# Up-projection weight staging two experts ahead, and a new order for the softmax exponentials, block flush and second layernorm transpose inside the MoE step

A Trainium2 kernel in raw Bass, reviewed for correctness before it was run.

## The reference

~~~python
import numpy as np
import jax
import jax.numpy as jnp
def _softmax(x, axis=-1):
    return jax.nn.softmax(x, axis=axis)
def _gelu(x):
    return jax.nn.gelu(x, approximate=True)
def _silu(x):
    return jax.nn.silu(x)
def _sigmoid(x):
    return jax.nn.sigmoid(x)
def _layernorm(x, axis=-1, eps=1e-05):
    m = jnp.mean(x, axis=axis, keepdims=True)
    v = jnp.var(x, axis=axis, keepdims=True)
    return (x - m) / jnp.sqrt(v + eps)
def _scatter_add(tgt, idx, src, axis=0):
    return tgt.at[idx].add(src)
def _segment_sum(src, seg, n):
    return jax.ops.segment_sum(src, seg, n)
kernel_name = 'mk_flamingo_gated_d1_seqx_r4_0a0707'
def setup_inputs(seed: int=0):
    np.random.seed(seed)
    _w = jnp.asarray
    def _rec_inputs():
        import jax
        import jax.numpy as jnp
        _rk = jax.random.key(seed)
        x = 7.22e-05 + 1 * jax.random.normal(jax.random.fold_in(_rk, 1), (4, 1024, 256), jnp.float32)
        _lenS = 1024 - jax.random.randint(jax.random.fold_in(_rk, 7), (4,), 0, max(1, 1024 // 4) + 1, jnp.int32)
        _lenS2 = 154 - jax.random.randint(jax.random.fold_in(_rk, 8), (4,), 0, max(1, 154 // 4) + 1, jnp.int32)
        _ctx_768P = jax.random.normal(jax.random.fold_in(_rk, 11), (4, 16, 192), jnp.float32)
        _ctx_768c = jax.random.dirichlet(jax.random.fold_in(_rk, 511), 0.3 * jnp.ones((16,), jnp.float32), (4, 154))
        _ctx_768t = jnp.einsum('bsk,bkd->bsd', _ctx_768c, _ctx_768P)
        _ctx_768t = _ctx_768t * jax.lax.rsqrt(jnp.mean(jnp.square(_ctx_768t)) + 1e-12) * 0.953939
        ctx_768 = -0.000191848 + 0.999787 * (_ctx_768t + 0.3 * jax.random.normal(jax.random.fold_in(_rk, 611), (4, 154, 192), jnp.float32))
        _validS = jnp.arange(1024)[None, :] < _lenS[:, None]
        _validS2 = jnp.arange(154)[None, :] < _lenS2[:, None]
        _causal = jnp.tril(jnp.ones((1024, 1024), dtype=bool))
        mask_BxS2_bk0 = jnp.logical_not(jnp.broadcast_to(_validS2[:, :], (4, 154)))
        _g = jax.random.normal(jax.random.fold_in(_rk, 9001), (2, 1), jnp.float32)
        _g = jnp.sign(_g) * jnp.maximum(jnp.abs(_g), 1.0) + (_g == 0) * 1.0
        g_xattn = _g[0]
        g_ffn = _g[1]
        return (x, ctx_768, mask_BxS2_bk0, g_xattn, g_ffn)
    x, ctx_768, mask_BxS2_bk0, g_xattn, g_ffn = _rec_inputs()
    def _L0_xattn_setup():
        import jax, jax.numpy as jnp
        import numpy as np
        HEADS = 8
        DIM_HEAD = 64
        QUERY_DIM = 256
        CONTEXT_DIM = 192
        INNER = HEADS * DIM_HEAD
        key = jax.random.key(seed)
        ks = jax.random.split(key, 8)
        b, n, j = (4, 512, 512)
        x = jax.random.normal(ks[0], (b, n, QUERY_DIM), dtype=jnp.float32)
        context = jax.random.normal(ks[1], (b, j, CONTEXT_DIM), dtype=jnp.float32)
        mask = jax.random.randint(ks[2], (b, j), 0, 2).astype(jnp.bool_)
        W_q = jax.random.normal(ks[3], (QUERY_DIM, INNER), dtype=jnp.float32) / np.sqrt(QUERY_DIM)
        W_k = jax.random.normal(ks[4], (CONTEXT_DIM, INNER), dtype=jnp.float32) / np.sqrt(CONTEXT_DIM)
        W_v = jax.random.normal(ks[5], (CONTEXT_DIM, INNER), dtype=jnp.float32) / np.sqrt(CONTEXT_DIM)
        W_o = jax.random.normal(ks[6], (INNER, QUERY_DIM), dtype=jnp.float32) / np.sqrt(INNER)
        b_o = jax.random.normal(ks[7], (QUERY_DIM,), dtype=jnp.float32) * 0.01
        return {'x': x, 'context': context, 'mask': mask, 'W_q': W_q, 'W_k': W_k, 'W_v': W_v, 'W_o': W_o, 'b_o': b_o}
    _L0_xattn_all = _L0_xattn_setup()
    _L0_xattn_in = {k: v for k, v in _L0_xattn_all.items() if k in ('W_q', 'W_k', 'W_v', 'W_o', 'b_o')}
    del _L0_xattn_all
    def _L0_ffn_setup():
        import jax, jax.numpy as jnp
        import numpy as np
        HIDDEN = 256
        MOE_INTER = 128
        SHARED_INTER = 512
        N_EXPERTS = 32
        TOP_K = 6
        N_GROUP = 8
        TOPK_GROUP = 4
        ROUTED_SCALE = 2.5
        def _relu2(x):
            return jnp.square(jax.nn.relu(x))
        def _router(x, gate_w, e_bias):
            T = x.shape[0]
            logits = x.astype(jnp.float32) @ gate_w.astype(jnp.float32).T
            scores = jax.nn.sigmoid(logits)
            sc = scores + e_bias[None, :]
            g = sc.reshape(T, N_GROUP, N_EXPERTS // N_GROUP)
            group_scores = jax.lax.top_k(g, 2)[0].sum(-1)
            group_idx = jax.lax.top_k(group_scores, TOPK_GROUP)[1]
            group_mask = jnp.zeros_like(group_scores).at[jnp.arange(T)[:, None], group_idx].set(1.0)
            score_mask = jnp.repeat(group_mask, N_EXPERTS // N_GROUP, axis=1)
            masked = jnp.where(score_mask > 0, sc, 0.0)
            topk_idx = jax.lax.stop_gradient(jax.lax.top_k(masked, TOP_K)[1])
            topk_w = jnp.take_along_axis(scores, topk_idx, axis=1)
            topk_w = topk_w / (topk_w.sum(-1, keepdims=True) + 1e-20)
            topk_w = topk_w * ROUTED_SCALE
            return (topk_idx, topk_w)
        if __name__ == '__main__':
            out = reference(**setup_inputs())
            print(out.shape, out.dtype)
        key = jax.random.key(seed)
        ks = jax.random.split(key, 6)
        s = 0.02
        return {'hidden_states': jax.random.normal(ks[0], (2, 256, HIDDEN), jnp.float32), 'gate_w': jax.random.normal(ks[1], (N_EXPERTS, HIDDEN), jnp.float32) * s, 'e_bias': jnp.zeros((N_EXPERTS,), jnp.float32), 'up_w': jax.random.normal(ks[2], (N_EXPERTS, MOE_INTER, HIDDEN), jnp.float32) * s, 'down_w': jax.random.normal(ks[3], (N_EXPERTS, HIDDEN, MOE_INTER), jnp.float32) * s, 'shared_up_w': jax.random.normal(ks[4], (SHARED_INTER, HIDDEN), jnp.float32) * s, 'shared_down_w': jax.random.normal(ks[5], (HIDDEN, SHARED_INTER), jnp.float32) * s}
    _L0_ffn_all = _L0_ffn_setup()
    _L0_ffn_in = {k: v for k, v in _L0_ffn_all.items() if k in ('gate_w', 'e_bias', 'up_w', 'down_w', 'shared_up_w', 'shared_down_w')}
    del _L0_ffn_all
    return {'x': x, 'ctx_768': ctx_768, 'mask_BxS2_bk0': mask_BxS2_bk0, 'g_xattn': g_xattn, 'g_ffn': g_ffn, 'L0_xattn_W_q': _L0_xattn_in['W_q'], 'L0_xattn_W_k': _L0_xattn_in['W_k'], 'L0_xattn_W_v': _L0_xattn_in['W_v'], 'L0_xattn_W_o': _L0_xattn_in['W_o'], 'L0_xattn_b_o': _L0_xattn_in['b_o'], 'L0_ffn_gate_w': _L0_ffn_in['gate_w'], 'L0_ffn_e_bias': _L0_ffn_in['e_bias'], 'L0_ffn_up_w': _L0_ffn_in['up_w'], 'L0_ffn_down_w': _L0_ffn_in['down_w'], 'L0_ffn_shared_up_w': _L0_ffn_in['shared_up_w'], 'L0_ffn_shared_down_w': _L0_ffn_in['shared_down_w']}
def reference(x, ctx_768, mask_BxS2_bk0, g_xattn, g_ffn, L0_xattn_W_q, L0_xattn_W_k, L0_xattn_W_v, L0_xattn_W_o, L0_xattn_b_o, L0_ffn_gate_w, L0_ffn_e_bias, L0_ffn_up_w, L0_ffn_down_w, L0_ffn_shared_up_w, L0_ffn_shared_down_w):
    import jax
    import jax.numpy as jnp
    def _L0_xattn_ref(x, context, mask, W_q, W_k, W_v, W_o, b_o):
        import jax, jax.numpy as jnp
        import numpy as np
        HEADS = 8
        DIM_HEAD = 64
        QUERY_DIM = 256
        CONTEXT_DIM = 192
        INNER = HEADS * DIM_HEAD
        b, n, _ = x.shape
        j = context.shape[1]
        scale = DIM_HEAD ** (-0.5)
        q = (x @ W_q).reshape(b, n, HEADS, DIM_HEAD)
        k = (context @ W_k).reshape(b, j, HEADS, DIM_HEAD)
        v = (context @ W_v).reshape(b, j, HEADS, DIM_HEAD)
        sim = jnp.einsum('bihd,bjhd->bhij', q, k) * scale
        max_neg = -jnp.finfo(sim.dtype).max
        sim = jnp.where(mask[:, None, None, :], sim, max_neg)
        attn = jax.nn.softmax(sim, axis=-1)
        out = jnp.einsum('bhij,bjhd->bihd', attn, v).reshape(b, n, INNER)
        return out @ W_o + b_o
    def _L0_ffn_ref(hidden_states, gate_w, e_bias, up_w, down_w, shared_up_w, shared_down_w):
        import jax, jax.numpy as jnp
        import numpy as np
        HIDDEN = 256
        MOE_INTER = 128
        SHARED_INTER = 512
        N_EXPERTS = 32
        TOP_K = 6
        N_GROUP = 8
        TOPK_GROUP = 4
        ROUTED_SCALE = 2.5
        def _relu2(x):
            return jnp.square(jax.nn.relu(x))
        def _router(x, gate_w, e_bias):
            T = x.shape[0]
            logits = x.astype(jnp.float32) @ gate_w.astype(jnp.float32).T
            scores = jax.nn.sigmoid(logits)
            sc = scores + e_bias[None, :]
            g = sc.reshape(T, N_GROUP, N_EXPERTS // N_GROUP)
            group_scores = jax.lax.top_k(g, 2)[0].sum(-1)
            group_idx = jax.lax.top_k(group_scores, TOPK_GROUP)[1]
            group_mask = jnp.zeros_like(group_scores).at[jnp.arange(T)[:, None], group_idx].set(1.0)
            score_mask = jnp.repeat(group_mask, N_EXPERTS // N_GROUP, axis=1)
            masked = jnp.where(score_mask > 0, sc, 0.0)
            topk_idx = jax.lax.stop_gradient(jax.lax.top_k(masked, TOP_K)[1])
            topk_w = jnp.take_along_axis(scores, topk_idx, axis=1)
            topk_w = topk_w / (topk_w.sum(-1, keepdims=True) + 1e-20)
            topk_w = topk_w * ROUTED_SCALE
            return (topk_idx, topk_w)
        if __name__ == '__main__':
            out = reference(**setup_inputs())
            print(out.shape, out.dtype)
        B, S, H = hidden_states.shape
        x = hidden_states.reshape(-1, H)
        T = x.shape[0]
        topk_idx, topk_w = _router(x, gate_w, e_bias)
        combine = jnp.zeros((T, N_EXPERTS), topk_w.dtype).at[jnp.arange(T)[:, None], topk_idx].add(topk_w)
        h = _relu2(jnp.einsum('th,eih->tei', x, up_w))
        h = h * combine[:, :, None]
        moe_out = jnp.einsum('tei,ehi->th', h, down_w)
        shared = _relu2(x @ shared_up_w.T) @ shared_down_w.T
        return (moe_out + shared).reshape(B, S, H)
    x = x + jnp.tanh(g_xattn[0]) * _L0_xattn_ref(_layernorm(x, axis=-1), ctx_768, mask_BxS2_bk0, L0_xattn_W_q, L0_xattn_W_k, L0_xattn_W_v, L0_xattn_W_o, L0_xattn_b_o)
    x = x + jnp.tanh(g_ffn[0]) * _L0_ffn_ref(_layernorm(x, axis=-1), L0_ffn_gate_w, L0_ffn_e_bias, L0_ffn_up_w, L0_ffn_down_w, L0_ffn_shared_up_w, L0_ffn_shared_down_w)
    return x
_drawn_inputs = setup_inputs
def setup_inputs(seed=0):
    import zlib
    import numpy as np
    out = dict(_drawn_inputs(seed))
    spreads = {'L0_ffn_e_bias': (0.0, 0.374)}
    factors = {'L0_xattn_b_o': 8.0, 'L0_ffn_gate_w': 3.297, 'L0_ffn_up_w': 2.71}
    for name, (base, spread) in spreads.items():
        noise = np.random.default_rng([zlib.crc32(name.encode()), seed]).standard_normal(out[name].shape)
        drawn = base * np.exp(spread * noise) if base else spread * noise
        out[name] = jnp.asarray(drawn.astype(out[name].dtype))
    for name, factor in factors.items():
        out[name] = (out[name] * factor).astype(out[name].dtype)
    return out
~~~

## The kernel before

This version passed the check below.

Parts that the change does not touch are left out, as marked.

~~~python
from contextlib import ExitStack
import concourse.bass as bass
from concourse import mybir
F32 = mybir.dt.float32
F32R = mybir.dt.float32r
BF16 = mybir.dt.bfloat16
I32 = mybir.dt.int32
U32 = mybir.dt.uint32
U8 = mybir.dt.uint8
ALU = mybir.AluOpType
ACT = mybir.ActivationFunctionType
AX_X = mybir.AxisListType.X
P = 128
EPS = 1e-5
BIG = 3.0e38
RSQRT_MAGIC = 1597463007.0
ROUTED_SCALE = 2.5
def flamingo_block(nc, x, ctx_t, mask, g_xattn, g_ffn, w_qt, w_k, w_v, w_o, b_o, gate_t, e_bias,
                   w_moe, eye, iota, out):
    n_tok, D = x.shape
    NB, CD, J = ctx_t.shape
    INNER = w_qt.shape[0]
    DH = 64
    NH = INNER // DH
    SCALE = float(DH) ** -0.5
    KC = D // P
    MC = INNER // P
    NE = e_bias.shape[0]
    NG, GE, TOPG, TOPK = 8, NE // 8, 4, 6
    NX = w_moe.shape[1]
    NS = NX - NE
    EW = KC * P
    BT = 512
    TB = BT // P
    N_BLK = n_tok // BT
    XT = NX // TB
    BLK_B = n_tok // NB // BT
    BANK_H = (3, 3, 2)
    HJ = NH * J
    NCH = -(-HJ // P)
    AV = [(m, c) for m in range(MC) for c in range(NCH)
          if c * P < (2 * m + 2) * J and (c + 1) * P > 2 * m * J]
    WIN = P + 2 * J + P
    MAP_A, MAP_U = KC * HJ, NCH * D
    MAPS = 2 * MAP_A + 2 * MAP_U
    MAP_BANKS = (4, 5, 6, 7, 0, 1, 2, 3, 4, 5, 6)
    NMB = len(MAP_BANKS)
    RING = 3
# ... lines 49 to 52 left out
    comb_dram = nc.dram_tensor("combine_weights", [NX, n_tok], F32, kind="Internal").ap()
    maps_dram = nc.dram_tensor("context_maps", [NB - 1, P, MAPS], F32, kind="Internal").ap()
    with ExitStack() as ctx:
        def sb(name, shape, dt):
            return ctx.enter_context(nc.sbuf_tensor(name, shape, dt))
        def sem(name):
            return ctx.enter_context(nc.semaphore(name))
        ps = ctx.enter_context(nc.psum_tensor("ps", [P, 8, 512], F32))
# ... lines 61 to 89 left out
        x1t_lo = sb("x1t_lo", [P, EW], F32R)
        prob = sb("prob", [P, NCH * P], F32)
        pt_hi = sb("pt_hi", [P, NCH * P], F32R)
        pt_lo = sb("pt_lo", [P, NCH * P], F32R)
        nmax = sb("nmax", [P, NH], F32)
        psum_exp = sb("psum_exp", [P, NH], F32)
        rsum = sb("rsum", [P, NH], F32)
        ln_s = sb("ln_s", [P, 16], F32)
# ... lines 98 to 127 left out
        raw_c = x1[:, :, :, :].rearrange("p a t d -> p (a t d)")
        ctx_raw = prob[:, 0:NB * 2 * J].rearrange("p (b c j) -> p b c j", b=NB, c=2)
        flat_hi = act_hi[:, :, :].rearrange("p a b -> p (a b)")
        flat_lo = act_lo[:, :, :].rearrange("p a b -> p (a b)")
# ... lines 132 to 160 left out
        s_s = sem("scores_psum")
        s_nm = sem("max_ready")
        s_p = sem("exp_ready")
        s_pn = sem("prob_ready")
        s_pt = sem("prob_t_psum")
# ... lines 166 to 175 left out
        s_cd = sem("combine_stored")
        s_wu = sem("up_staged")
        s_wd = sem("down_staged")
        s_cb = [sem(f"combine_row_{i}") for i in range(RING)]
        s_up = sem("hidden_psum")
        s_sq = sem("squared")
        s_g = sem("weighted_hidden")
# ... lines 183 to 195 left out
        def map_columns(n):
            if n < 6:
                return n // 3 * HJ + sum(BANK_H[:n % 3]) * J, BANK_H[n % 3] * J
            return 2 * MAP_A + (n - 6) * 2 * D, 2 * D
        @block.sync
        def _(sp):
# ... lines 202 to 235 left out
            with sp.Fori(0, 3) as i:
                sp.dma_start(w_raw[:, bass.ds(i * (NX // 3), NX // 3), :], w_moe[:, bass.ds(i * (NX // 3), NX // 3), :]).then_inc(s_wm, 16)
            sp.wait_ge(s_xn[0], 1)
            load_x(1)
# ... lines 240 to 242 left out
            def store_combine(T):
                sp.wait_ge(s_cts, T + 2)
                sp.wait_ge(s_cd, 16 * T + 16)
                sp.dma_start(comb_dram[NS:NX, bass.ds(T * P, P)], comb_t[:]).then_inc(s_cd, 16)
            def load_row(B, t, k, first):
                X = NX * B + XT * t + k
# ... lines 249 to 251 left out
                sp.dma_start(comb_b[:, k % RING, :],
                             comb_dram[XT * t + k, bass.ds(B * BT, BT)].partition_broadcast(P)
                             ).then_inc(s_cb[k % RING], 16)
            def store_block(B):
# ... lines 256 to 261 left out
            def tile_step(B, t, first, flush, tail, main, head):
                T = TB * (B + 1) + t
                if head:
                    load_x(T + 1)
                for k in range(XT):
                    load_row(B, t, k, first)
                    if first and k == NS - 1:
                        store_combine(T - 1)
                    if tail and not first and k == 6:
                        store_combine(T - 1)
                    if flush and k == 5:
                        store_block(B - 1)
                    if flush and k == 6:
                        free_residual(B - 1)
            with sp.Fori(1, TB) as t:
                load_x(t + 1)
                store_combine(t - 1)
            def next_context(B):
                i = sp.snap(B // BLK_B) if not isinstance(B, int) else B // BLK_B
                sp.wait_ge(s_o, TB * B + 2 * TB)
                load_context(i)
            def moe_block(B, first_block, attend, go_on, load=False):
                tile_step(B, 0, True, not first_block, True, attend, attend)
                if go_on or not attend:
                    with sp.Fori(1, TB) as t:
                        tile_step(B, t, False, False, attend, attend, attend)
                else:
                    with sp.Fori(1, TB - 1) as t:
                        tile_step(B, t, False, False, True, True, True)
                    tile_step(B, TB - 1, False, False, True, True, False)
                if load:
                    next_context(B)
            moe_block(0, True, True, True, True)
            with sp.Fori(0, N_BLK // 2 - 2) as i:
                moe_block(2 * i + 1, False, True, True)
                moe_block(2 * i + 2, False, True, True, True)
            moe_block(N_BLK - 3, False, True, True)
            moe_block(N_BLK - 2, False, True, False)
            moe_block(N_BLK - 1, False, False, False)
            store_block(N_BLK - 1)
            sp.wait_ge(s_st, 16 * N_BLK)
        @block.gpsimd
        def _(pool):
            nc.gpsimd.memset(w_cols[:, kv_0:kv_0 + 2 * HJ + 2 * MC * WIN], 0.0)
            pool.drain()
            nc.gpsimd.memset(ones[:], 1.0).then_inc(s_kz, 1)
            pool.drain()
            pool.wait_ge(s_wm, 16 * 3)
            def stage(X, e, k, first_col, hi, lo, s_free, s_lo):
                raw = w_raw[:, bass.ds(e, 1), first_col:first_col + EW].rearrange("p a n -> p (a n)")
                r = k % RING
                pool.wait_ge(s_free, X + 1)
                nc.gpsimd.tensor_tensor(hi[:, r, :], raw, ones[:].broadcast_to([P, EW]), ALU.mult)
                pool.drain()
                nc.gpsimd.tensor_tensor(lo[:, r, :], raw, hi[:, r, :].bitcast(F32), ALU.subtract).then_inc(s_lo, 1)
            with pool.Fori(0, N_BLK) as B:
                with pool.Fori(0, TB) as t:
                    for k in range(XT):
                        X = NX * B + XT * t + k
                        stage(X, XT * t + k, k, 0, wu_hi, wu_lo, s_up, s_wu)
                        stage(X, XT * t + k, k, EW, wd_hi, wd_lo, s_dn, s_wd)
        @block.scalar
        def _(act):
            act.wait_ge(s_const, 16 * 8)
            nc.scalar.activation(tanh_g[:], gates[:], ACT.Tanh).then_inc(s_tanh, 1)
            def context(b, place):
                for src_0, dst in ((0, k_hi), (2, v_hi)):
                    act.wait_ge(s_kvp, 2 * b + 3 + src_0 // 2)
                    for m in range(MC):
                        src = ps[:, src_0 + m // 3, (m % 3) * J:(m % 3 + 1) * J]
                        for i in range(2):
                            r = slice(i * DH, (i + 1) * DH)
                            o = k_hi[r, 2 * m + i, :] if dst is k_hi else v_hi[r, m, P + i * J:P + (i + 1) * J]
                            ins = nc.scalar.activation(o, src[r, :], ACT.Copy)
                        if m >= 2:
                            ins.then_inc(s_kvh, 1)
                act.wait_ge(s_ms, 16 * b + 16)
                for n, bank in enumerate(MAP_BANKS):
                    at, size = map_columns(n)
                    act.wait_ge(s_mp, NMB * b + n + 1)
                    nc.scalar.activation(place[:, at:at + size], ps[:, bank, 0:size], ACT.Copy).then_inc(s_mh, 1)
            act.wait_ge(s_kz, 1)
            with act.Fori(0, NB // 2) as i:
                context(2 * i, staged)
                context(2 * i + 1, maps)
            act.sem_inc(s_cts, 1)
            def normed_t(T, ln):
                act.wait_ge(s_xt[ln], T + 1)
                if ln == 0:
                    nc.scalar.activation(x1t_hi[:], att[:, 0, 0:EW], ACT.Copy).then_inc(s_xth, 1)
                else:
                    dst = x2t_hi[:, bass.ds(T // TB % 2, 1), :, bass.ds(T % TB * P, P)].rearrange("p a c n -> p (a c) n")
                    nc.scalar.activation(dst, att[:, 2, 0:EW].rearrange("p (c n) -> p c n", c=KC), ACT.Copy)
                    nc.scalar.activation(x2t_f[:], att[:, 2, 0:EW], ACT.Copy).then_inc(s_x2f, 1)
            def exps(T):
                h = 0
                for bank, nh in enumerate(BANK_H):
                    act.wait_ge(s_nm, 3 * T + bank + 1)
                    for i in range(nh):
                        ins = nc.scalar.activation(prob[:, h * J:(h + 1) * J], att[:, bank, i * J:(i + 1) * J], ACT.Exp,
                                                   bias=nmax[:, h:h + 1], scale=SCALE, accum_out=psum_exp[:, h:h + 1])
                        h += 1
                    ins.then_inc(s_p, 1)
            def prob_t(T):
                for bank in range(3):
                    n = min(4, NCH - 4 * bank) * P
                    act.wait_ge(s_pt, 3 * T + bank + 1)
                    nc.scalar.activation(pt_hi[:, 512 * bank:512 * bank + n], att[:, bank, 0:n], ACT.Copy).then_inc(s_pth, 1)
            def logits_exp(T):
                act.wait_ge(s_l, T + 1)
                nc.scalar.activation(exp_l[:], att[:, 2, 320:320 + NE], ACT.Exp, scale=-1.0).then_inc(s_e, 1)
            def combine_t(T):
                act.wait_ge(s_ct, T + 1)
                act.wait_ge(s_cd, 16 * T + 16)
                nc.scalar.activation(comb_t[:], att[0:NE, 2, 384:512], ACT.Copy).then_inc(s_cts, 1)
            def hidden_hi(X, k):
                act.wait_ge(s_g, X + 4)
                nc.scalar.activation(act_hi[:, k % RING, :], act_f[:, k % RING, :], ACT.Copy).then_inc(s_gh, 1)
            def hidden(X, k):
                a = act_f[:, k % RING, :]
                act.wait_ge(s_up, X + 4)
                nc.scalar.activation(a, hid[:, k % RING, :], ACT.Relu)
                act.drain()
                nc.scalar.activation(a, a, ACT.Square).then_inc(s_sq, 1)
            def sum_scaled(B):
                act.wait_ge(s_dn, NX * B + NX + 3)
                for c in range(KC):
                    nc.scalar.activation(y_t[:, c, :], acc[:, c, :], ACT.Copy, scale=tanh_g[:, 1:2]).then_inc(s_y, 1)
            def tile_step(B, t, first, flush, tail, main, head):
                T = TB * (B + 1) + t
                for k in range(XT):
                    X = NX * B + XT * t + k
                    if not (first and not flush and k == 0):
                        hidden_hi(X - 1, (k - 1) % RING)
                    if flush and k == 2:
                        sum_scaled(B - 1)
                    hidden(X, k)
                    if main and k == 1:
                        exps(T)
                    if k == 3:
                        if tail:
                            combine_t(T - 1)
                        if main:
                            prob_t(T)
                    if head and k == 5:
                        normed_t(T + 1, 0)
                    if main and k == 6:
                        normed_t(T, 1)
                    if main and k == 7:
                        logits_exp(T)
            def lone_tile(t, first):
                exps(t)
                prob_t(t)
                normed_t(t + 1, 0)
                if not first:
                    combine_t(t - 1)
                normed_t(t, 1)
                logits_exp(t)
            normed_t(0, 0)
            lone_tile(0, True)
            with act.Fori(1, TB) as t:
                lone_tile(t, False)
            def moe_block(B, first_block, attend, go_on):
                tile_step(B, 0, True, not first_block, True, attend, attend)
                if go_on or not attend:
                    with act.Fori(1, TB) as t:
                        tile_step(B, t, False, False, attend, attend, attend)
                else:
                    with act.Fori(1, TB - 1) as t:
                        tile_step(B, t, False, False, True, True, True)
                    tile_step(B, TB - 1, False, False, True, True, False)
            moe_block(0, True, True, True)
            with act.Fori(0, N_BLK // 2 - 2) as i:
                moe_block(2 * i + 1, False, True, True)
                moe_block(2 * i + 2, False, True, True)
            moe_block(N_BLK - 3, False, True, True)
            moe_block(N_BLK - 2, False, True, False)
            moe_block(N_BLK - 1, False, False, False)
            hidden_hi(NX * N_BLK - 1, (NX - 1) % RING)
            sum_scaled(N_BLK - 1)
        @block.vector
        def _(dve):
            V = nc.vector
# ... lines 445 to 448 left out
            V.memset(mask_u8[:], 1)
            V.memset(prob[:, HJ:NCH * P], 0.0)
            V.memset(comb[:], 0.0)
            V.memset(row0[:], 0.0)
# ... lines 453 to 455 left out
            dve.drain()
            V.memset(nmax[:], 0.0).then_inc(s_zero, 1)
            dve.sem_inc(s_g, 3)
            dve.sem_inc(s_x1, 2)
# ... lines 460 to 473 left out
            def context(b, place, more):
                for src_0, hi in ((0, k_hi), (2, v_hi)):
                    for m in range(MC):
# ... lines 477 to 479 left out
                        for i in range(2):
                            r = slice(i * DH, (i + 1) * DH)
                            if hi is k_hi:
                                h, l = k_hi[r, 2 * m + i, :], k_lo[r, 2 * m + i, :]
                            else:
                                h, l = [a[r, m, P + i * J:P + (i + 1) * J] for a in (v_hi, v_lo)]
                            ins = V.tensor_tensor(l, src[r, :], h.bitcast(F32), ALU.subtract)
                        if m >= 2:
                            ins.then_inc(s_kvl, 1)
                if more:
                    split(ctx_hi, ctx_lo, ctx_raw[:, bass.ds(b + 1, 1), :, :].rearrange("p a c j -> p (a c) j")
                          ).then_inc(s_win, 1)
                for n, bank in enumerate(MAP_BANKS):
                    at, size = map_columns(n)
                    low = at + (MAP_A if n < 6 else MAP_U)
                    dve.wait_ge(s_mh, NMB * b + n + 1)
                    V.tensor_tensor(place[:, low:low + size], ps[:, bank, 0:size],
                                    place[:, at:at + size].bitcast(F32), ALU.subtract).then_inc(s_ml, 1)
            for b in range(NB):
# ... lines 499 to 523 left out
            def norm_in(T):
                dve.wait_ge(s_x, 16 * T + 16)
                norm(T, 0, half_of_x(T), x_n1[:])
            def normed_t(T, ln):
                dve.wait_ge((s_xth, s_x2f)[ln], T + 1)
                if ln == 0:
                    V.tensor_tensor(x1t_lo[:], att[:, 0, 0:EW], x1t_hi[:].bitcast(F32), ALU.subtract).then_inc(s_xtl[ln], 1)
                else:
                    par, col = T // TB % 2, T % TB * P
                    hi = x2t_hi[:, bass.ds(par, 1), :, bass.ds(col, P)].rearrange("p a c n -> p (a c) n")
                    lo = x2t_lo[:, bass.ds(par, 1), :, bass.ds(col, P)].rearrange("p a c n -> p (a c) n")
                    V.tensor_tensor(lo, att[:, 2, 0:EW].rearrange("p (c n) -> p c n", c=KC), hi.bitcast(F32),
                                    ALU.subtract).then_inc(s_xtl[ln], 1)
            def maxima(T):
                h = 0
                for bank, nh in enumerate(BANK_H):
                    dve.wait_ge(s_s, 3 * T + bank + 1)
                    V.tensor_reduce(rsum[:, h:h + nh], att[:, bank, 0:nh * J].rearrange("p (a j) -> p a j", a=nh),
                                    op=ALU.max, axis=AX_X)
                    dve.drain()
                    V.tensor_scalar(nmax[:, h:h + nh], rsum[:, h:h + nh], -SCALE, None, ALU.mult).then_inc(s_nm, 1)
                    h += nh
            def normalise(T):
                dve.wait_ge(s_p, 3 * T + 3)
                V.reciprocal(rsum[:], psum_exp[:])
                dve.drain()
                p3 = prob[:, 0:HJ].rearrange("p (h j) -> p h j", h=NH)
                V.tensor_tensor(p3, p3, rsum[:].unsqueeze(2).broadcast_to([P, NH, J]), ALU.mult).then_inc(s_pn, 1)
            def prob_t(T):
                for bank in range(3):
                    n = min(4, NCH - 4 * bank) * P
                    dve.wait_ge(s_pth, 3 * T + bank + 1)
                    V.tensor_tensor(pt_lo[:, 512 * bank:512 * bank + n], att[:, bank, 0:n],
                                    pt_hi[:, 512 * bank:512 * bank + n].bitcast(F32), ALU.subtract).then_inc(s_ptl, 1)
            def residual(T, blk):
                dve.wait_ge(s_o, T + 1)
                dve.wait_ge(s_x1free, blk)
                V.tensor_tensor(x_n2, att[:, 1, 0:D], bias_o[:], ALU.add)
                dve.drain()
                V.scalar_tensor_tensor(residual_of(T), x_n2, tanh_g[:, 0:1], half_of_x(T), ALU.mult, ALU.add).then_inc(s_x1, 1)
# ... lines 564 to 607 left out
            def router_weights():
# ... lines 609 to 619 left out
                total = grp[:, 72:73]
                V.tensor_tensor_reduce(out=weighted[:], in0=sel[:], in1=score[:], scale=1.0, scalar=0.0,
                                       op0=ALU.mult, op1=ALU.add, accum_out=total)
                dve.drain()
                V.tensor_scalar(total, total, 1e-20, None, ALU.add)
                dve.drain()
                V.reciprocal(total, total)
                dve.drain()
                V.tensor_scalar(comb[:, 0:NE], weighted[:], total, ROUTED_SCALE, ALU.mult, ALU.mult).then_inc(s_c, 1)
            def hidden_lo(X, k):
                r = k % RING
                dve.wait_ge(s_gh, X + 1)
                V.tensor_tensor(act_lo[:, r, :], act_f[:, r, :], act_hi[:, r, :].bitcast(F32), ALU.subtract).then_inc(s_gl, 1)
            def hidden(X, B, t, k):
                r = k % RING
                dve.wait_ge(s_sq, X + 1)
                dve.wait_ge(s_cb[r], 16 * ((NX // RING) * B + (XT // RING) * t + k // RING + 1))
                V.tensor_tensor(act_f[:, r, :], act_f[:, r, :], comb_b[:, r, :], ALU.mult).then_inc(s_g, 1)
            def add_sum(B):
                for j in range(2):
                    dst = x1[:, bass.ds(B % 2, 1), 2 * j:2 * j + 2, :].rearrange("p a t d -> p (a t d)")
                    dve.wait_ge(s_yt, 2 * B + j + 1)
                    V.tensor_tensor(dst, acc[:, j, :], dst, ALU.add).then_inc(s_out, 1)
            def tile_step(B, t, first, flush, tail, main, head):
                T = TB * (B + 1) + t
                for k in range(XT):
                    X = NX * B + XT * t + k
                    if not (first and not flush and k == 0):
                        hidden_lo(X - 1, (k - 1) % RING)
                    if flush and k == 2:
                        add_sum(B - 1)
                    hidden(X, B, t, k)
                    if k == 0:
                        if tail:
                            router_masked()
                        if main:
                            maxima(T)
                    if tail and k == 1:
                        router_weights()
                    if main and k == 2:
                        normalise(T)
                    if main and k == 3:
                        prob_t(T)
                    if head and k == 4:
                        norm_in(T + 1)
                    if main and k == 4:
                        residual(T, B + 1)
                    if main and k == 5:
                        norm_out(T)
                    if head and k == 5:
                        normed_t(T + 1, 0)
                    if main and k == 6:
                        normed_t(T, 1)
                    if main and k == 8:
                        router_groups(T)
            def lone_tile(t, first):
                maxima(t)
                if not first:
                    router_masked()
                normalise(t)
                prob_t(t)
                norm_in(t + 1)
                if not first:
                    router_weights()
                residual(t, 1)
                normed_t(t + 1, 0)
                norm_out(t)
                normed_t(t, 1)
                router_groups(t)
            dve.wait_ge(s_tanh, 1)
            norm_in(0)
            normed_t(0, 0)
            lone_tile(0, True)
            with dve.Fori(1, TB) as t:
                lone_tile(t, False)
            def moe_block(B, first_block, attend, go_on):
                tile_step(B, 0, True, not first_block, True, attend, attend)
                if go_on or not attend:
                    with dve.Fori(1, TB) as t:
                        tile_step(B, t, False, False, attend, attend, attend)
                else:
                    with dve.Fori(1, TB - 1) as t:
                        tile_step(B, t, False, False, True, True, True)
# ... lines 703 to 709 left out
            moe_block(N_BLK - 1, False, False, False)
            hidden_lo(NX * N_BLK - 1, (NX - 1) % RING)
            add_sum(N_BLK - 1)
        @block.tensor
        def _(pe):
            pe.sem_inc(s_up, 3)
            pe.sem_inc(s_dn, 3)
            pe.sem_inc(s_kvp, 2)
            pe.wait_ge(s_kz, 1)
            with pe.Fori(0, NB) as b:
                pe.wait_ge(s_win, b + 1)
                pe.wait_ge(s_ml, NMB * b + NMB)
                for bank_0, w_hi, w_lo, n_split in ((0, wk_hi, wk_lo, 1), (2, wv_hi, wv_lo, 2)):
                    pe.wait_ge(s_split, n_split)
                    for m in range(MC):
                        for c in range(2):
                            w = slice(c * INNER + m * P, c * INNER + (m + 1) * P)
                            ins = three(ps[:, bank_0 + m // 3, (m % 3) * J:(m % 3 + 1) * J], w_hi[:, w], w_lo[:, w],
                                        ctx_hi[:, c, :], ctx_lo[:, c, :], c == 0, c == 1)
                    ins.then_inc(s_kvp, 1)
                pe.wait_ge(s_split, 3)
                pe.wait_ge(s_kvl, 4 * b + 2)
                for n in range(6):
                    c, h0, nh = n // 3, sum(BANK_H[:n % 3]), BANK_H[n % 3]
                    for h in range(h0, h0 + nh):
                        w = slice(h // 2 * D + c * P, h // 2 * D + (c + 1) * P)
                        ins = three(ps[:, MAP_BANKS[n], (h - h0) * J:(h - h0 + 1) * J], wq_hi[:, w], wq_lo[:, w],
                                    k_hi[:, h, :], k_lo[:, h, :], True, True)
                    ins.then_inc(s_mp, 1)
                pe.wait_ge(s_kvl, 4 * b + 4)
                for c in range(NCH):
                    bank = MAP_BANKS[6 + c // 2]
                    if c == 4:
                        pe.wait_ge(s_ml, NMB * b + NMB + 3)
                    pairs = [m for m, ch in AV if ch == c]
                    for m in pairs:
                        at = P + c * P - 2 * m * J
                        w = slice(m * D, (m + 1) * D)
                        ins = three(ps[:, bank, c % 2 * D:(c % 2 + 1) * D], v_hi[:, m, at:at + P], v_lo[:, m, at:at + P],
                                    wo_hi[:, w], wo_lo[:, w], m == pairs[0], m == pairs[-1])
                    if c % 2:
                        ins.then_inc(s_mp, 1)
            pe.wait_ge(s_ml, NMB * NB + NMB)
            pe.wait_ge(s_mask, 1)
            def normed_t(T, ln):
                x_n = (x_n1, x_n2)[ln]
                pe.wait_ge(s_xn[ln], T + 1)
                if ln == 1:
                    pe.wait_ge(s_cts, T + 1)
                for c in range(KC):
                    ins = nc.tensor.transpose(att[:, 2 * ln, c * P:(c + 1) * P], x_n[:, c * P:(c + 1) * P], ident[:])
                ins.then_inc(s_xt[ln], 1)
            def scores(T, b):
                pe.wait_ge(s_xtl[0], T + 1)
                if not (isinstance(T, int) and T == 0):
                    pe.wait_ge(s_e, T)
                h0 = 0
                for bank, nh in enumerate(BANK_H):
                    nc.tensor.matmul(att[:, bank, 0:nh * J].rearrange("p (a j) -> p a j", a=nh), row0[:],
                                     mask_add[:, bass.ds(b, 1), :].broadcast_to([P, nh, J]),
                                     start=True, stop=False, skip_group_check=True)
                    n = slice(h0 * J, (h0 + nh) * J)
                    for c in range(KC):
                        f = slice(c * P, (c + 1) * P)
                        ins = three(att[:, bank, 0:nh * J], x1t_hi[:, f], x1t_lo[:, f], a_hi[:, c, n], a_lo[:, c, n], False, c == KC - 1)
                    ins.then_inc(s_s, 1)
                    h0 += nh
            def prob_t(T, tail):
                pe.wait_ge(s_pn, T + 1)
                if tail:
                    combine_t(T - 1)
                for c in range(NCH):
                    if tail and c == 8:
                        pe.wait_ge(s_cts, T + 1)
                    ins = nc.tensor.transpose(att[:, c // 4, c % 4 * P:(c % 4 + 1) * P], prob[:, c * P:(c + 1) * P], ident[:])
                    if c % 4 == 3 or c == NCH - 1:
                        ins.then_inc(s_pt, 1)
            def attn_out(T):
                pe.wait_ge(s_ptl, 3 * T + 3)
                for c in range(NCH):
                    r = slice(c * P, (c + 1) * P)
                    ins = three(att[:, 1, 0:D], pt_hi[:, r], pt_lo[:, r], u_hi[:, c, :], u_lo[:, c, :], c == 0, c == NCH - 1)
                ins.then_inc(s_o, 1)
            def logits(T):
                pe.wait_ge(s_xtl[1], T + 1)
                for c in range(KC):
                    ins = nc.tensor.matmul(att[:, 2, 320:320 + NE], x2t_f[:, c * P:(c + 1) * P], gate_w[:, c, :],
                                           start=c == 0, stop=c == KC - 1, skip_group_check=True)
                ins.then_inc(s_l, 1)
            def combine_t(T):
                pe.wait_ge(s_c, T + 1)
                pe.wait_ge(s_cts, T + 1)
                nc.tensor.transpose(att[:, 2, 384:512], comb[:], ident[:]).then_inc(s_ct, 1)
            def up(X, B, k):
                r = k % RING
                pe.wait_ge(s_wu, X + 1)
                for c in range(KC):
                    w = slice(c * P, (c + 1) * P)
                    hi = x2t_hi[:, bass.ds(B % 2, 1), c, :].rearrange("p a n -> p (a n)")
                    lo = x2t_lo[:, bass.ds(B % 2, 1), c, :].rearrange("p a n -> p (a n)")
                    ins = three(hid[:, r, :], wu_hi[:, r, w], wu_lo[:, r, w], hi, lo, c == 0, c == KC - 1)
                ins.then_inc(s_up, 1)
            def down(X, k, start, stop):
                r = k % RING
                pe.wait_ge(s_wd, X + 1)
                pe.wait_ge(s_gl, X + 1)
                for c in range(KC):
                    w = slice(c * P, (c + 1) * P)
                    ins = three(acc[:, c, :], wd_hi[:, r, w], wd_lo[:, r, w], act_hi[:, r, :], act_lo[:, r, :], start, stop)
                ins.then_inc(s_dn, 1)
            def loads_before(B):
                return 16 * ((B + 1) // BLK_B)
            def sum_t(B):
                pe.wait_ge(s_y, 2 * B + 2)
                for i in range(TB):
                    for c in range(KC):
                        ins = nc.tensor.transpose(acc[:, i // 2, i % 2 * D + c * P:i % 2 * D + (c + 1) * P],
                                                  y_t[:, c, i * P:(i + 1) * P], ident[:])
                    if i % 2:
                        ins.then_inc(s_yt, 1)
            def tile_step(B, t, first, flush, tail, main, head):
                T = TB * (B + 1) + t
                for k in range(XT):
                    X = NX * B + XT * t + k
                    up(X, B, k)
                    if flush and k == 2:
                        sum_t(B - 1)
                        pe.wait_ge(s_out, 2 * B + 2)
                    if not first or flush or k >= 2:
                        down(X - 2, (k - 2) % RING, first and k == 2, first and k == 1)
                    if main and k == 0:
                        if first and not (isinstance(B, int) and B == 0):
                            pe.wait_ge(s_am, loads_before(B))
                        scores(T, (B + 1) // BLK_B)
                    if k == 3:
                        if main:
                            prob_t(T, tail)
                        elif tail:
                            combine_t(T - 1)
                    if main and k == 4:
                        if first and not (isinstance(B, int) and B == 0):
                            pe.wait_ge(s_um, loads_before(B))
                        attn_out(T)
                    if head and k == 5:
                        normed_t(T + 1, 0)
                    if main and k == 6:
                        normed_t(T, 1)
                    if main and k == 7:
                        logits(T)
            def lone_tile(t, first):
                scores(t, 0)
                prob_t(t, False)
                attn_out(t)
                normed_t(t + 1, 0)
                if not first:
                    combine_t(t - 1)
                normed_t(t, 1)
                logits(t)
            normed_t(0, 0)
            lone_tile(0, True)
            with pe.Fori(1, TB) as t:
                lone_tile(t, False)
            def moe_block(B, first_block, attend, go_on):
                pe.wait_ge(s_xtl[1], TB * B + TB)
                tile_step(B, 0, True, not first_block, True, attend, attend)
                if go_on or not attend:
                    with pe.Fori(1, TB) as t:
                        tile_step(B, t, False, False, attend, attend, attend)
                else:
                    with pe.Fori(1, TB - 1) as t:
                        tile_step(B, t, False, False, True, True, True)
# ... lines 881 to 887 left out
            moe_block(N_BLK - 1, False, False, False)
            for e in (NX - 2, NX - 1):
                down(NX * (N_BLK - 1) + e, e, False, e == NX - 1)
            sum_t(N_BLK - 1)
_INS = ["x", "ctx_t", "mask", "g_xattn", "g_ffn", "w_qt", "w_k", "w_v", "w_o", "b_o", "gate_t", "e_bias",
        "w_moe", "eye", "iota"]
def kernel(x, ctx_768, mask_BxS2_bk0, g_xattn, g_ffn, L0_xattn_W_q, L0_xattn_W_k, L0_xattn_W_v, L0_xattn_W_o,
# ... lines 895 to 910 left out
    arrays = {
# ... lines 912 to 920 left out
        "iota": np.tile(np.arange(len(L0_ffn_gate_w), dtype=np.float32), (P, 1)),
# ... lines 922 to 924 left out
    for name in _INS:
        a = np.ascontiguousarray(arrays[name])
        feeds[f"in_{name}"] = a
        args.append(nc.dram_tensor(f"in_{name}", a.shape, mybir.dt.from_np(a.dtype), kind="ExternalInput").ap())
    out = nc.dram_tensor("out", arrays["x"].shape, F32, kind="ExternalOutput").ap()
# ... lines 930 to 933 left out
~~~

## The change

GpSimd now splits the up-projection weights of expert X+2 while it splits the down-projection weights of expert X, so that TensorE's `up` does not wait for staging. The exponentials are issued one PSUM bank at a time around the `hidden` work instead of as one long run. The block flush (`sum_scaled`, `add_sum`) moves to the end of step 1, and the transposed second layernorm moves to step 7 on all three engines. The arithmetic is meant to stay the same.

~~~diff
--- before.py
+++ after.py
@@ -313,13 +313,16 @@
                 pool.wait_ge(s_free, X + 1)
                 nc.gpsimd.tensor_tensor(hi[:, r, :], raw, ones[:].broadcast_to([P, EW]), ALU.mult)
                 pool.drain()
                 nc.gpsimd.tensor_tensor(lo[:, r, :], raw, hi[:, r, :].bitcast(F32), ALU.subtract).then_inc(s_lo, 1)
+            for k in range(2):
+                stage(k, k, k, 0, wu_hi, wu_lo, s_up, s_wu)
             with pool.Fori(0, N_BLK) as B:
                 with pool.Fori(0, TB) as t:
                     for k in range(XT):
                         X = NX * B + XT * t + k
-                        stage(X, XT * t + k, k, 0, wu_hi, wu_lo, s_up, s_wu)
+                        ahead = XT * t + k + 2 if k + 2 < XT else (XT * t + k + 2) % NX
+                        stage(X + 2, ahead, k + 2, 0, wu_hi, wu_lo, s_up, s_wu)
                         stage(X, XT * t + k, k, EW, wd_hi, wd_lo, s_dn, s_wd)
         @block.scalar
         def _(act):
             act.wait_ge(s_const, 16 * 8)
@@ -352,17 +355,16 @@
                 else:
                     dst = x2t_hi[:, bass.ds(T // TB % 2, 1), :, bass.ds(T % TB * P, P)].rearrange("p a c n -> p (a c) n")
                     nc.scalar.activation(dst, att[:, 2, 0:EW].rearrange("p (c n) -> p c n", c=KC), ACT.Copy)
                     nc.scalar.activation(x2t_f[:], att[:, 2, 0:EW], ACT.Copy).then_inc(s_x2f, 1)
-            def exps(T):
-                h = 0
-                for bank, nh in enumerate(BANK_H):
-                    act.wait_ge(s_nm, 3 * T + bank + 1)
-                    for i in range(nh):
-                        ins = nc.scalar.activation(prob[:, h * J:(h + 1) * J], att[:, bank, i * J:(i + 1) * J], ACT.Exp,
-                                                   bias=nmax[:, h:h + 1], scale=SCALE, accum_out=psum_exp[:, h:h + 1])
-                        h += 1
-                    ins.then_inc(s_p, 1)
+            def exps(T, bank):
+                act.wait_ge(s_nm, 3 * T + bank + 1)
+                h0 = sum(BANK_H[:bank])
+                for i in range(BANK_H[bank]):
+                    h = h0 + i
+                    ins = nc.scalar.activation(prob[:, h * J:(h + 1) * J], att[:, bank, i * J:(i + 1) * J], ACT.Exp,
+                                               bias=nmax[:, h:h + 1], scale=SCALE, accum_out=psum_exp[:, h:h + 1])
+                ins.then_inc(s_p, 1)
             def prob_t(T):
                 for bank in range(3):
                     n = min(4, NCH - 4 * bank) * P
                     act.wait_ge(s_pt, 3 * T + bank + 1)
@@ -392,26 +394,28 @@
                 for k in range(XT):
                     X = NX * B + XT * t + k
                     if not (first and not flush and k == 0):
                         hidden_hi(X - 1, (k - 1) % RING)
-                    if flush and k == 2:
+                    if main and k == 1:
+                        exps(T, 0)
+                    hidden(X, k)
+                    if flush and k == 1:
                         sum_scaled(B - 1)
-                    hidden(X, k)
-                    if main and k == 1:
-                        exps(T)
+                    if main and k in (1, 2):
+                        exps(T, k)
                     if k == 3:
                         if tail:
                             combine_t(T - 1)
                         if main:
                             prob_t(T)
                     if head and k == 5:
                         normed_t(T + 1, 0)
-                    if main and k == 6:
+                    if main and k == 7:
                         normed_t(T, 1)
-                    if main and k == 7:
                         logits_exp(T)
             def lone_tile(t, first):
-                exps(t)
+                for bank in range(3):
+                    exps(t, bank)
                 prob_t(t)
                 normed_t(t + 1, 0)
                 if not first:
                     combine_t(t - 1)
@@ -645,11 +649,11 @@
                 for k in range(XT):
                     X = NX * B + XT * t + k
                     if not (first and not flush and k == 0):
                         hidden_lo(X - 1, (k - 1) % RING)
-                    if flush and k == 2:
+                    hidden(X, B, t, k)
+                    if flush and k == 1:
                         add_sum(B - 1)
-                    hidden(X, B, t, k)
                     if k == 0:
                         if tail:
                             router_masked()
                         if main:
@@ -667,9 +671,9 @@
                     if main and k == 5:
                         norm_out(T)
                     if head and k == 5:
                         normed_t(T + 1, 0)
-                    if main and k == 6:
+                    if main and k == 7:
                         normed_t(T, 1)
                     if main and k == 8:
                         router_groups(T)
             def lone_tile(t, first):
@@ -831,8 +835,10 @@
                 T = TB * (B + 1) + t
                 for k in range(XT):
                     X = NX * B + XT * t + k
                     up(X, B, k)
+                    if main and k == 7:
+                        normed_t(T, 1)
                     if flush and k == 2:
                         sum_t(B - 1)
                         pe.wait_ge(s_out, 2 * B + 2)
                     if not first or flush or k >= 2:
@@ -851,10 +857,8 @@
                             pe.wait_ge(s_um, loads_before(B))
                         attn_out(T)
                     if head and k == 5:
                         normed_t(T + 1, 0)
-                    if main and k == 6:
-                        normed_t(T, 1)
                     if main and k == 7:
                         logits(T)
             def lone_tile(t, first):
                 scores(t, 0)
~~~

## The check

The check is the build for the chip, then a run in the instruction-level simulator with its race detector on. The run must end, and the outputs must be finite and agree with the reference within bounds. The ways it can end:

A. it passes
B. a data race: two accesses to the same memory (SBUF, PSUM or DRAM) that nothing orders, a PSUM bank conflict among them
C. a semaphore race: a wait that different increments can meet, or an increment or clear that is not ordered with a wait and can change what the wait sees
D. deadlock or hang: instructions wait on each other for ever, whether the build finds the cycle, the simulator stops, or the run times out
E. NaN or inf turns up in an output or on the way
F. wrong values: finite, but they differ from the reference by more than the check allows
G. a read of memory that was never written or still holds another tile's data, or an access out of bounds
H. the build refuses the kernel: no space, an operand or instruction that the hardware rules do not allow, or a check of the builder such as low-precision accumulation
I. the chip stops the program with an error

## The review, before the run

Constants: NE=32, NS=4, NX=36, TB=4, XT=9, RING=3, N_BLK=8. XT is a multiple of RING, so `(k + 2) % RING` equals the ring slot of X+2.

**wu ring (Pool writes, PE reads).** `pe.sem_inc(s_up, 3)` makes s_up equal X+4 after up(X). `stage(X + 2, …)` waits for X+3, which is up(X-1), the last reader of slot (X+2)%3. PE waits `s_wu, X + 1`, and the two prologue stages keep that count aligned. The surplus stages at the end are 288 and 289. They wait for s_up 289 and 290, and s_up ends at 291, so they finish and nothing reads them. At start all three slots of wu were already filled early in the old version.

**Expert index.** For k≤6 the largest index is 27+6+2=35. For k=7 and 8 it is (9t+9)%36 and (9t+10)%36, so t=3 gives 0 and 1, the next block's first experts. This is the only visible modulo of a loop register by a number that is not a power of two; the others visible are `% 2` and `% TB`. It relies on the expression lowering accepting it.

**Pool/PE cycle.** Pool step X needs up(X-1) and down(X-3), both in PE step X-1. PE step X needs the up stage from Pool step X-2 and the down stage of X-2. There is no cycle. At start Pool stages up 0, 1, 2 and down 0, then waits for up(0), which needs only s_wu≥1 from Pool.

**hid, act_f, act_hi.** up(X) follows down(X-3) in PE order, and down(X-3) waits `s_gl, X + 1` for that expert. Old reads of the slot are therefore complete even though ACT's hidden(X1) now comes after `exps(T, 0)`.

**Exponentials.** Bank 0 waits for s_nm 3T+1. DVE issues `maxima(T)` in step 0, before anything that needs hidden(X1). Banks 1 and 2 follow hidden(X1) and hidden(X2). s_p still gets three increments per tile, and `normalise` waits for 3T+3 after hidden(X2), which ACT issues before bank 2. prob is overwritten only after the next scores, which follow PE's transposes. ACT and DVE are never in the same score bank together.

**Flush.** `sum_scaled(B-1)` waits for s_dn 36B+3, which is down(36B-1), issued in PE step 1. That needs hidden_lo(36B-1), done in DVE step 0. DVE's `add_sum` in step 1 waits for PE's `sum_t` in step 2. `sum_t` needs up(X2) and ACT's s_y, neither of which depends on later DVE work. hidden(X1) already precedes `add_sum`, so ACT's next `hidden_hi` is not blocked. PE still waits `s_out, 2 * B + 2` before restarting acc. Bank 0 of acc is read while PE writes the other bank.

**Second layernorm.** `norm_out` in step 5 raises s_xn[1]. In step 7 PE runs up, the transposes, down(X5) and then logits. ACT waits for s_xt[1], DVE for s_x2f, logits for s_xtl[1] and `logits_exp` for s_l. down(X5) needs hidden_lo(X5) from DVE step 6, so there is no cycle. Earlier readers of att bank 2 are closed by s_ptl and s_cts, and the next scores wait for s_e. x2t_f is rewritten only after the previous s_l. x_n2 is next written by the next tile's residual, which waits for a later PE output. Block entry waits s_xtl[1] at TB*B+TB, which step 7 of the last tile meets.

**Same-engine hazards.** The moved work on ACT and DVE writes different tiles from its new neighbours. The drains inside `hidden` and `stage` remain.

**Last block.** With main false, the exponentials and the layernorm are skipped on every engine together. The flush remains on all three.

**Numerics and reads.** The same operations run on the same operands, and no new region is read before it is written.

The place that deserves the least trust is the `% NX` index, followed by the flush handshake across ACT, PE and DVE, which closes in the trace above.

A 0.83, B 0.04, C 0.01, D 0.03, E 0.01, F 0.02, G 0.01, H 0.04, I 0.01

Forecast: A.

## The result

The version passed the check.

## Which parts matter

Each of these was run through the same check:

- the change without its part at lines 317 to 317 (from `with pool.Fori(0, N_BLK) as B:`) of the kernel before: read memory that it had not written, or went out of bounds ("RuntimeError: Attempt to read data for sbuf tensor wu_hi (id: 7) accessed memory that's uninitialized")

## Why

**Up-projection ring, `wu_hi` and `wu_lo`.** The run with a part left out bears on this ring: it shows that the two stages before the loop are needed. In the loop, `stage(X + 2, ahead, k + 2, 0, wu_hi, wu_lo, s_up, s_wu)` fills slot (X+2)%3, while `up` waits only for a count: `pe.wait_ge(s_wu, X + 1)`.

The two stages before the loop fill slots 0 and 1 and raise `s_wu` to 2. The n-th increment therefore still belongs to expert n-1. Without them, the first stage of the loop fills slot 2 and raises `s_wu` to 1. `up(0)` passes its wait and reads slot 0, which nothing has written. That run ended with "Attempt to read data for sbuf tensor wu_hi (id: 7) accessed memory that's uninitialized".

**Reuse of a slot.** `pool.wait_ge(s_free, X + 1)`, called with X+2, asks for `s_up` ≥ X+3. `pe.sem_inc(s_up, 3)` makes that the end of `up(X-1)`, the last reader of slot (X+2)%3. The last two stages, 288 and 289, wait for 289 and 290. `s_up` ends at 291, so Pool finishes.

**Expert index.** XT is 9, a multiple of RING, so `k + 2` names the same slot as X+2. For k of 7 and 8 at t=3 the raw index is 36 and 37. `% NX` turns these into 0 and 1, the first experts of the next block. Without the modulo the slice would pass the 36 experts of `w_moe` (not run).

**Exponentials.** `exps(T, 0)` now stands before `hidden(X, k)` at k=1. Its wait on `s_nm` is met by `maxima(T)`, which DVE issues in step 0 after `hidden` for step 0. `hidden(X, k)` on ACT waits for `s_up`. PE issues that `up` after a `down` that waited for `s_gl`, so the old contents of the `act_f` slot have been read. `normalise` still waits for `3 * T + 3`, and the three calls still give three increments.

**Flush.** ACT's `sum_scaled(B - 1)` needs the last `down` of the old block, which PE issues in step 1. DVE's `add_sum(B - 1)` waits for `s_yt`, which `sum_t` raises in PE step 2 after `s_y`. ACT reaches `s_y` with work from DVE that precedes `add_sum`: `hidden_lo`, `hidden` and, in blocks that attend, `maxima(T)`, all in step 0.

Had `add_sum` been placed before `maxima` in step 0, there would be a cycle in blocks that attend. DVE would wait for PE's `s_yt`, PE for ACT's `s_y`, and ACT, stopped at `exps(T, 0)`, for DVE's `s_nm` (not run). PE restarts `acc` only after `pe.wait_ge(s_out, 2 * B + 2)`.

**Second layernorm.** PE, ACT and DVE all moved it to step 7. PE issues `up`, then the transposes, then `down`, then `logits`. `down(X - 2)` needs the `hidden_lo` of DVE step 6, so `down` is not held by DVE's step 7. `logits` waits for `s_xtl[1]`, and `scores` of the next tile waits for `s_e`. Bank 2 of `att` is therefore read before it is written again. If ACT alone had stayed at step 6, ACT would wait there for `s_xt[1]`, which PE raises only after `up` of step 7. That `up` needs no ACT work from step 7, so this might cost only time (not run).

**Not settled.** Only the prologue was tested by leaving it out. That the reorderings of exponentials, flush and layernorm are safe rests on the one passing run and on the trace above. Parts of `load_row` and all of the body of `store_block`, with any semaphore waits in them, are among the lines left out.

## On a chip

The pass shows order and values in the simulator, not that the new schedule is faster on a chip. The Trainium skill's page "SBUF — State Buffer" says that a Vector instruction with two SBUF inputs and a GpSimd instruction that reads SBUF contend for a shared port pair, so that whichever starts second waits for the other to finish, and both kinds occur here, so the gain from staging ahead remains to be measured.

## The review in hindsight

The forecast of A was right. The deciding step was the count for the `wu` ring: "PE waits `s_wu, X + 1`, and the two prologue stages keep that count aligned." The run without the prologue confirms that the prologue is needed.

The review stated the alignment but did not work out the failure without it: `s_wu` reaches 1 while slot 0 is unwritten. It put its least trust in the `% NX` index and the flush handshake; the pass shows that the build accepted the modulo and that the flush ended. Its wrap-around values, the surplus stages' waits for 289 and 290 against a final 291, and the dependency walk over PE, ACT and DVE agree with the code as printed.

## What to carry to other kernels

When a producer is moved n items ahead of its consumer, check that the semaphore still counts the same items as the slots. A count of finished stages does not say which slot was filled, so a loop that stages item X+n leaves the first n items to be staged before it. Without those stages the run here read a slot of `wu_hi` that had never been written. Check also the tail: the surplus stages must find their free-slot waits met, and their index must stay inside the tensor.
